# A change to a kernel

A Trainium2 kernel in raw Bass. Each change is traced through the code before it is run; then its result is given, and at the end why.

## The inputs

From the reference program:

~~~python
kernel_name = 'mk_flamingo_gated_d2_seqx_r2_d0c4ad'
~~~

The reference program's inputs, by name, type and shape:

~~~text
x: float32 [4, 1024, 1024]
ctx_2048: float32 [4, 1024, 1024]
g_xattn: float32 [2]
g_ffn: float32 [2]
L0_ffn_weight: float32 [1024, 1024]
L0_ffn_norm_weight: float32 [1024]
L1_ffn_router_w: float32 [1024, 8]
L1_ffn_Wa: float32 [8, 1024, 128]
L1_ffn_Wb: float32 [8, 128, 1024]
~~~

## The kernel

This version passes the check below. Parts that the changes do not touch are left out, as marked.

~~~python
from contextlib import ExitStack
import concourse.bass as bass
from concourse import mybir
P = 128
B, S, D = 4, 1024, 1024
TILES = B * S // P
PER_BATCH = S // P
KB = D // P
HALF = 512
E, RANK = 8, 128
HEAD_ROWS = 128
FP8_MAX, ACT_EPS, W_EPS = 448.0, 1e-4, 1e-6
LN_EPS, RMS_EPS = 1e-5, 1e-6
QP, SCALE_EPS = 127.0, 1e-5
NORM_EPS = 1e-12
AMP = 256.0
W_AMP = 2.0 ** 15
PROB_AMP = 1024.0
HID_SHRINK = 2.0 ** -12
ROUND_INT = 1.5 * 2.0 ** 23
ROUND_FP8 = 1.5 * 2.0 ** 20
STEP_FP8 = 2.0 ** 20
FP8_MIN_NORMAL = 2.0 ** -6
EXP_MASK = 0x7F80
SPLIT7 = 2.0 ** 17 + 1.0
TINY = 1e-17
F32, F16, BF16 = mybir.dt.float32, mybir.dt.float16, mybir.dt.bfloat16
U32, U16 = mybir.dt.uint32, mybir.dt.uint16
ALU = mybir.AluOpType
ACT = mybir.ActivationFunctionType
AX = mybir.AxisListType
ds = bass.ds
FIRST, LAST = -10, TILES + 1
C_ABS, C_ROUND, C_FILL, C_MAX = 10, 9, 8, 19
PREP = 24
X_RING, C_RING = 7, 12
# ... lines 37 to 42 stand in the diff
X_EARLY = 2
PREP_TILES = (25, 26, 27)
FILL = 2.0 ** 8
class Signal:
    def __init__(self, sem, per):
        self.sem, self.per = sem, per
    def at(self, tile, k=None, shift=0):
        return tile * self.per + (self.per * shift + (self.per if k is None else k))
def flamingo_two_layers(nc, x, ctx_in, g_xattn, g_ffn, w0, gamma, router_w, wa, wb, out):
    x_rows = x.rearrange("b s d -> (b s) d")
    c_rows = ctx_in.rearrange("b s d -> (b s) d")
    c_columns = ctx_in.rearrange("b (s r) (k q) -> b k s r q", s=GROUPS, k=KB)
    c_sets = ctx_in.rearrange("b (s r) (k q) -> b r s k q", s=GROUPS, k=KB)
    o_rows = out.rearrange("b s d -> (b s) d")
    x1_rows = nc.dram_tensor("x1_scratch", (B * S, D), F32, kind="Internal").ap()
    def rows(t, tile):
        return t[ds(tile * P, P), :]
    with ExitStack() as stack:
        def sb(name, shape, dt=F32):
            return stack.enter_context(nc.sbuf_tensor(name, shape, dt))
        def signal(name, per=1):
            return Signal(stack.enter_context(nc.semaphore(name)), per)
        def signals(name, n, per=1):
            return [signal(f"{name}{i}", per) for i in range(n)]
        tern = sb("tern", [P, KB, D], F16)
        wa_both = sb("wa_both", [P, 2, KB, D], F16)
        wa_hi, wa_lo = wa_both[:, 0], wa_both[:, 1]
        wb_hi, wb_lo = sb("wb_hi", [P, E, D], F16), sb("wb_lo", [P, E, D], F16)
        probs = sb("probs", [P, 2 * KB * D], F16)
        arena = [None, None] + [sb(f"arena{i}", [P, KB * D], F16) for i in range(2, 4)]
        slot = [sb(f"slot{i}", [P, D]) for i in range(14)]
        gamma_b = sb("gamma_b", [P, D])
        rw_hl = sb("rw_hl", [P, KB, 2 * E], F16)
        gate_in, gate = sb("gate_in", [P, 4]), sb("gate", [P, 4])
        neg_half, neg_one = sb("neg_half", [P, TILES]), sb("neg_one", [P, 1])
        half_pow = sb("half_pow", [P, 2])
        head_tab = sb("head_tab", [P, TILES, 3])
        row_tab = sb("row_tab", [P, TILES, 2])
        row_ab = sb("row_ab", [P, TILES])
# ... lines 82 to 122 left out
        BK = PER_BATCH * KB
        own_block, csafe = slot[13][:, HALF:HALF + BK], slot[13][:, HALF + BK:HALF + 2 * BK]
        cjunk = slot[13][:, HALF + 2 * BK:HALF + 3 * BK]
        cam = slot[13][:, HALF + 3 * BK:HALF + 3 * BK + 2 * PER_BATCH].rearrange("p (b i) -> p b i", b=2)
        diag = slot[13][:, D - 2 * P:D].bitcast(F16).rearrange("p (b n) -> p b n", b=2)
        cham, crh, cbm, crb = small(PER_BATCH), small(PER_BATCH), small(), small()
# ... lines 129 to 136 left out
        ea, ec, eden, erec = (small(TILES) for i in range(4))
# ... lines 138 to 178 left out
        cf_d, cf_k, cf_diag, cf_tab = signal("cf_d", 12), signal("cf_k", 2), signal("cf_diag", 2), signal("cf_tab", 4)
        c_a, c_s, c_u, c_q = (signal(f"c_{n}") for n in ("a", "s", "u", "q"))
        c_fill, c_out = signal("c_fill", 2), signal("c_out", 2)
# ... lines 182 to 186 left out
        mm1, e_x1, x1_out, e_st, e_sq, e_max = (signal("mm1"), signal("e_x1"), signal("x1_out", 16), signal("e_st"),
                                                signal("e_sq"), signal("e_max"))
        st_in, st_red = signals("st_in", 2, 16), signal("st_red")
        s0_in, s0_red, gamma_in = signal("s0_in", 16), signal("s0_red"), signal("gamma_in", 16)
        wf_dve, wf_pe, wf_pool = signal("wf_dve"), signal("wf_pe"), signal("wf_pool")
        wf_root = signal("wf_root")
        wp_in, w_n, w_clip, w_tern, w_turned = (signals("wp_in", 2, 48), signal("w_n"), signal("w_clip"), signal("w_tern"),
                                                signal("w_turned", 16))
        w_hi_set, w_lo_set = signal("w_hi_set", 2), signal("w_lo_set", 2)
        g_pool, g_dve, g_pe, go = signal("g_pool"), signal("g_dve"), signal("g_pe"), signal("go")
        xa_in, s2_y, s2_qt, s2_mm, s2_x2 = (signals("xa_in", 3, 16), signal("s2_y", 3), signal("s2_qt", 16),
                                            signal("s2_mm"), signal("s2_x2"))
        l3_st, l3_p, l3_t, l3_hi, l3_lo = (signal("l3_st", 3), signal("l3_p", 3), signal("l3_t"), signal("l3_hi"),
                                           signal("l3_lo"))
        kx_in, k_hi, k_lo, k_turned = signal("kx_in", 16), signal("k_hi"), signal("k_lo"), signal("k_turned", 16)
        s_sc, s_mx, s_nb, s_exp, s_ri = (signal("s_sc", 8), signal("s_mx", 8), signal("s_nb", 8),
                                         signal("s_exp", 8), signal("s_ri", 16))
        s_ph, s_pl, s_pv, s_x3 = signal("s_ph", 8), signal("s_pl", 8), signal("s_pv", 2), signal("s_x3", 2)
        s_pt = signal("s_pt0", 16 * KB // 2), signal("s_pt1", 16 * KB // 2)
        l4_st, l4_p, l4_n, l4_t, l4_hi, l4_lo = (signal("l4_st", 3), signal("l4_p", 3), signal("l4_n", 4),
                                                 signal("l4_t"), signal("l4_hi"), signal("l4_lo"))
        m_turned, r_mm, r_d, r_exp, r_comb = (signal("m_turned", 16), signal("r_mm"), signal("r_d", 11),
                                              signal("r_exp"), signal("r_comb", 2))
        h_mm, h_s, h_hi, h_lo, h_turned = (signal("h_mm", 2), signal("h_s", 2), signal("h_hi", 2), signal("h_lo", 2),
                                           signal("h_turned", 16))
        h_part = signals("h_part", 2, 32)
        o_mm, o_x4, o_out = signal("o_mm", 2), signal("o_x4", 2), signal("o_out", 16)
        block = stack.enter_context(nc.Block())
        def weight_tile(kind, r):
            if kind == 0:
                return w0[ds(r * P, P), :]
            if kind == 1:
                return wa[:, ds(r * P, P), :].rearrange("e k r -> k e r")
            return wb[ds(r, 1), :, :].rearrange("e r n -> (e r) n")
        def weight_slot(t, kind):
            return t.rearrange("p (e r) -> p e r", e=E) if kind == 1 else t
        def after(eng, sig, tile, k=None):
            if tile >= 0:
                eng.wait_ge(sig.sem, sig.at(tile, k))
# ... lines 226 to 232 stand in the diff
            return start <= m < TILES
        def load_c_rows(eng, m, r):
            b, i = divmod(m, PER_BATCH)
            ring = c_in[m % C_RING]
            eng.dma_start(C[m % C_RING][:, r * P:(r + 1) * P], c_sets[b, i * CHUNK + r]).then_inc(ring.sem, 16)
        def load_c_columns(eng, m, count, k, sig):
            b, i = divmod(m, PER_BATCH)
            at = m % C_RING
            if at == C_RING - 1:
                ring, first = slot[4][:], 0
            else:
                ring, first = (tern, wb_hi, wb_lo)[at // 4][:].rearrange("p e n -> p (e n)").bitcast(F32), at % 4
            dst = ring[k::KB, first * D:(first + count) * D].rearrange("p (r q) -> p r q", q=P)
            src = c_columns[b, k][:, i * CHUNK:(i + count) * CHUNK]
            eng.dma_start(dst, src).then_inc(sig.sem, 16)
        def c_loaded(eng, m):
            for g, (first, count) in enumerate(C_GROUPS):
                if first <= m < first + count:
                    eng.wait_ge(c0_in[g].sem, c0_in[g].at(0))
                    return
            if C_PAIRS.get(m, 1) == 0:
                m -= 1
            earlier = [k for k in range(C_RING, m) if k % C_RING == m % C_RING and C_PAIRS.get(k, 1)]
            eng.wait_ge(c_in[m % C_RING].sem, c_in[m % C_RING].at(len(earlier)))
        @block.sync
        def _(sp):
            def load_c(m):
                count = C_PAIRS.get(m, 1)
                if count == 0:
                    return
                after(sp, c_q, m + count - 1 - C_RING)
                if count == 2:
                    for k in range(KB):
                        load_c_columns(sp, m, count, k, c_in[m % C_RING])
                else:
                    for r in range(CHUNK):
                        load_c_rows(sp, m, r)
            for n in range(X_EARLY):
                sp.dma_start(XP[n], rows(x_rows, n)).then_inc(x_in[n].sem, 16)
# ... lines 272 to 280 left out
                if n >= X_RING:
                    sp.wait_ge(x1_out.sem, x1_out.at(n - X_RING))
                    sp.wait_ge(e_sq.sem, e_sq.at(n - X_RING))
                sp.dma_start(XP[n % X_RING], rows(x_rows, n)).then_inc(x_in[n % 2].sem, 16)
            def load_stat(t):
                kind, r = divmod(t, KB)
                after(sp, st_red, t - 2)
                sp.dma_start(weight_slot(WST[t % 2][:], kind + 1), weight_tile(kind + 1, r)).then_inc(st_in[t % 2].sem, 16)
            def load_sum(t):
                if t == 0:
                    sp.wait_ge(gsq.sem, 1)
                after(sp, s0_red, t - 1)
                if t < KB:
                    sp.dma_start(gamma_b[:], weight_tile(0, t)).then_inc(s0_in.sem, 16)
                else:
                    sp.dma_start(gamma_b[:], gamma.partition_broadcast(P)).then_inc(gamma_in.sem, 16)
            def load_prep(r):
                if r < 2:
                    sp.wait_ge(st_red.sem, st_red.at(2 * KB - 1))
                    sp.wait_ge(c_q.sem, c_q.at(TILES - 1))
                else:
                    sp.wait_ge(w_lo_set.sem, w_lo_set.at(r - 2))
                    sp.wait_ge(w_tern.sem, w_tern.at(r - 2))
                if r == KB // 2 + 1:
                    sp.wait_ge(x1_out.sem, x1_out.at(PREP_TILES[-1]))
                    sp.wait_ge(e_sq.sem, e_sq.at(PREP_TILES[-1]))
                for kind in range(3):
                    sp.dma_start(weight_slot(raw(kind, r), kind), weight_tile(kind, r)).then_inc(wp_in[r % 2].sem, 16)
            def turn_x(n):
                sp.wait_ge(x_hi.sem, x_hi.at(n))
                sp.wait_ge(x_lo.sem, x_lo.at(n))
                after(sp, mm1, n - 2)
                for i in range(2):
                    sp.dma_start_transpose(blocks(XT[n % 2][i]), XHL[n % 2][i]).then_inc(x_turned[n % 2].sem, 16)
            def turn_w0(r):
                sp.wait_ge(w_tern.sem, w_tern.at(r))
                sp.dma_start_transpose(tern[:, :, r * P:(r + 1) * P], W0T).then_inc(w_turned.sem, 16)
            def store_x1(n):
                sp.wait_ge(e_x1.sem, e_x1.at(n))
# ... lines 320 to 327 stand in the diff
                if is_c(j + C_MAX + 1, C_RING):
# ... lines 329 to 334 stand in the diff
                    turn_w0(j - PREP)
                if is_x(j - 1):
                    store_x1(j - 1)
                if SUM_FROM - 1 <= j < SUM_FROM + KB:
                    load_sum(j - SUM_FROM + 1)
                for r in range(KB):
                    late = 1 if r % 2 and r > KB // 2 else 2
                    if j == PREP - late + r:
                        load_prep(r)
            sp.wait_ge(x1_out.sem, x1_out.at(TILES - 1))
            for n in range(3):
                sp.dma_start(X2[n][:], rows(x1_rows, n)).then_inc(xa_in[n].sem, 16)
            sp.wait_ge(w_lo_set.sem, w_lo_set.at(KB - 1))
            sp.dma_start(KX[:], rows(c_rows, 0)).then_inc(kx_in.sem, 16)
            sp.wait_ge(go.sem, 1)
            def load_k(n):
                after(sp, k_lo, n - 1)
                sp.dma_start(KX[:], rows(c_rows, n)).then_inc(kx_in.sem, 16)
            def load_x1(n):
                if n >= 3:
                    sp.wait_ge(s_x3.sem, s_x3.at(n - 3))
                sp.dma_start(X2[n % 3][:], rows(x1_rows, n)).then_inc(xa_in[n % 3].sem, 16)
            def store_last(h):
                cols = slice(h * HALF, (h + 1) * HALF)
                sp.wait_ge(o_x4.sem, o_x4.at(TILES - 1, h + 1))
                sp.dma_start(rows(o_rows, TILES - 1)[:, cols], X3[(TILES - 1) % 2][:, cols]).then_inc(o_out.sem, 16)
            def turn_hidden_half(n, h):
                sp.wait_ge(h_hi.sem, h_hi.at(n, h + 1))
                sp.wait_ge(h_lo.sem, h_lo.at(n, h + 1))
                after(sp, o_mm, n - 1)
                for part in range(2):
                    first = part * KB + h * KB // 2
                    sp.dma_start_transpose(blocks(HT)[:, first:first + KB // 2], T42[:, first * P:(first + KB // 2) * P])\
                      .then_inc(h_part[h].sem, 16)
            def store_out(n):
                sp.wait_ge(o_x4.sem, o_x4.at(n))
                sp.dma_start(rows(o_rows, n), X3[n % 2]).then_inc(o_out.sem, 16)
            def turn_quantised(n):
                sp.wait_ge(s2_y.sem, s2_y.at(n))
# ... lines 374 to 397 left out
            for n in range(-2, TILES + 2):
# ... lines 399 to 415 left out
                if before and n - 2 < TILES - 1:
# ... lines 417 to 426 left out
            for h in range(2):
                turn_hidden_half(TILES - 1, h)
            for h in range(2):
                store_last(h)
            sp.wait_ge(o_out.sem, o_out.at(TILES))
        @block.gpsimd
        def _(pool):
# ... lines 434 to 463 left out
            def c_tables(b):
                heads = slice(b * PER_BATCH, (b + 1) * PER_BATCH)
                pool.wait_ge(cf_d.sem, cf_d.at(b, 8))
# ... lines 467 to 495 left out
            for n in range(X_EARLY):
                x_rstd(n)
            for n in range(X_EARLY):
                x_round(n)
            for n in range(X_EARLY):
                x_low(n)
            for j in range(FIRST, LAST + 1):
                if is_c(j + C_ROUND):
                    c_round(j + C_ROUND)
                if is_x(j + 4) and j + 4 >= X_EARLY:
                    x_rstd(j + 4)
                if is_x(j + 2) and j + 2 >= X_EARLY:
# ... lines 508 to 512 left out
                if j in TABLE_STEPS:
                    c_tables((j + C_ABS) // PER_BATCH)
# ... lines 515 to 518 left out
                if j == TILES - 1:
                    row_norms(0, 0, TILES - 2)
            row_norms(1, TILES - 2, 2)
# ... lines 522 to 551 left out
            for n in range(-1, TILES + 1):
# ... lines 553 to 580 left out
        def _(act):
# ... lines 582 to 602 left out
            def c_abs(m):
                b, i = divmod(m, PER_BATCH)
                if i == 0:
                    act.wait_ge(cf_k.sem, cf_k.at(b))
                after(act, c_q, m - 2)
                act.activation(CSTEP[m % 2], C[m % C_RING], ACT.Abs, scale=cstep[:, b % 2:b % 2 + 1]).then_inc(c_a.sem, 1)
            def c_evict(m, half):
                b, i = divmod(m, PER_BATCH)
                act.wait_ge(c_fill.sem, c_fill.at(m, half + 1))
                if i == 0:
                    after(act, mm1, (b - 1) * PER_BATCH - 1)
                r = i * CHUNK + half * HALF_CHUNK
                act.activation(w_out[b % 2][:, :, :, r:r + HALF_CHUNK], filled, ACT.Identity, scale=1.0 / FILL)\
                   .then_inc(c_out.sem, 1)
            def x1_square(n):
                act.wait_ge(e_st.sem, e_st.at(n))
                after(act, e_max, n - 1)
                act.activation(SQ, XP[n % X_RING], ACT.Square, bias=row_tab[:, n, 0:1],
                               accum_out=row_tab[:, n, 1:2]).then_inc(e_sq.sem, 1)
            def weight_high(r):
                act.wait_ge(wp_in[r % 2].sem, wp_in[r % 2].at(r // 2))
                if r >= KB // 2:
                    act.wait_ge(w_lo_set.sem, w_lo_set.at(KB // 2 - 1))
                act.activation(raw(0, r), raw(0, r), ACT.Identity, scale=winv[:]).then_inc(w_n.sem, 1)
                act.activation(wa_hi[:, r, :], raw(1, r), ACT.Identity, scale=wamp[:, 0:1]).then_inc(w_hi_set.sem, 1)
                act.activation(wb_hi[:, r, :], raw(2, r), ACT.Identity, scale=wamp[:, 1:2]).then_inc(w_hi_set.sem, 1)
            def weight_stat(t):
                act.wait_ge(st_in[t % 2].sem, st_in[t % 2].at(t // 2))
                act.activation(WST[t % 2][:], WST[t % 2][:], ACT.Square, accum_out=wst[:, KB + t:KB + t + 1])\
                   .then_inc(st_red.sem, 1)
            for n in range(X_EARLY):
                centre(n)
            for n in range(X_EARLY):
                x_scale(n)
            for n in range(X_EARLY):
                x_high(n)
            for j in range(FIRST, LAST + 1):
                if j == -5:
                    act.wait_ge(const_in.sem, 48)
                    act.activation(gate[:], gate_in[:], ACT.Tanh).then_inc(gates.sem, 1)
                    act.activation(GSQ[:], gamma_b[:], ACT.Square).then_inc(gsq.sem, 1)
                if j == PREP:
# ... lines 645 to 651 stand in the diff
                if is_x(j + 2) and j + 2 >= X_EARLY:
                    x_scale(j + 2)
                if is_c(j + C_FILL):
                    c_evict(j + C_FILL, 0)
                if is_x(j + 4) and j + 4 >= X_EARLY:
                    centre(j + 4)
                if is_c(j + C_FILL):
# ... lines 659 to 665 stand in the diff
                if is_x(j - 1):
                    x1_square(j - 1)
            act.wait_ge(go.sem, 1)
            def key_high(n):
                act.wait_ge(kx_in.sem, kx_in.at(n))
                act.activation(KHL[n % 2][0], KX[:], ACT.Identity, scale=head_tab[:, n, 0:1]).then_inc(k_hi.sem, 1)
            def exp(n, c):
                act.wait_ge(s_mx.sem, s_mx.at(n, c + 1))
                act.activation(nbias[c % 2][:], nmx[c % 2][:], ACT.Identity, scale=head_tab[:, n, 1:2]).then_inc(s_nb.sem, 1)
                act.wait_ge(s_nb.sem, s_nb.at(n, c + 1))
                if c >= 2:
                    act.wait_ge(s_pl.sem, s_pl.at(n, c - 1))
                else:
                    after(act, s_pl, n - 1, KB - 1 + c)
                act.activation(PF[c % 2], sc[:, c % 2, :], ACT.Exp, bias=nbias[c % 2][:], scale=head_tab[:, n, 1:2],
                               accum_out=rsum[c % 2][:]).then_inc(s_exp.sem, 1)
            def prob_high(n, c):
                act.wait_ge(s_ri.sem, s_ri.at(n, 2 * c + 2))
                chunks = s_pt[c % 2]
                if n > 0 or c >= 2:
                    act.wait_ge(chunks.sem, chunks.at(n, 16 * (c // 2)))
                act.activation(PH[c % 2], PF[c % 2], ACT.Identity, scale=rinv[c % 2][:]).then_inc(s_ph.sem, 1)
            def query_full(n):
                act.wait_ge(l3_p.sem, l3_p.at(n))
                after(act, s2_y, n)
                act.activation(T3[:], X2[n % 3][:], ACT.Identity, bias=nb3[:], scale=rs3[:]).then_inc(l3_t.sem, 1)
            def query_high(n):
                act.wait_ge(l3_t.sem, l3_t.at(n))
                after(act, s_sc, n - 2)
                act.copy(QHL[n % 2][0], T3[:]).then_inc(l3_hi.sem, 1)
            def rows_full(n):
                act.wait_ge(l4_p.sem, l4_p.at(n))
                act.activation(T4[:], X3[n % 2], ACT.Identity, bias=nb4[:], scale=rs4[:]).then_inc(l4_t.sem, 1)
            def rows_high(n):
                act.wait_ge(l4_t.sem, l4_t.at(n))
                after(act, h_turned, n - 1)
                act.copy(T4HL[0], T4[:]).then_inc(l4_hi.sem, 1)
            def router_exp(n):
                act.wait_ge(r_d.sem, r_d.at(n, 5))
# ... lines 705 to 710 left out
            for n in range(-1, TILES + 1):
# ... lines 712 to 714 left out
                if nxt:
                    key_high(n + 1)
                if cur:
                    prob_high(n, 0)
                    exp(n, 1)
                if nxt:
                    query_full(n + 1)
                if cur:
                    prob_high(n, 1)
                if nxt:
                    query_high(n + 1)
                if cur:
                    exp(n, 2)
                if prev:
                    rows_full(n - 1)
                    rows_high(n - 1)
                if cur:
                    prob_high(n, 2)
                    exp(n, 3)
                    prob_high(n, 3)
                    exp(n, 4)
                if prev:
                    router_exp(n - 1)
                if cur:
                    prob_high(n, 4)
                if prev:
                    hidden_high(n - 1, 0)
                if cur:
                    exp(n, 5)
                    prob_high(n, 5)
                    exp(n, 6)
                if prev:
                    hidden_high(n - 1, 1)
                if cur:
                    prob_high(n, 6)
                    exp(n, 7)
                    prob_high(n, 7)
        @block.tensor
        def _(pe):
# ... lines 754 to 760 stand in the diff
                if half == 0:
                    pe.wait_ge(c_q.sem, c_q.at(m))
# ... lines 763 to 770 stand in the diff
                        pe.wait_ge(wf_dve.sem, 10)
                else:
                    pe.wait_ge(c_out.sem, c_out.at(m, 1))
                for i in range(HALF_CHUNK):
                    r = half * HALF_CHUNK + i
                    mm = pe.matmul(fills[:, 2 * i * P:2 * (i + 1) * P], CQ[m % 2][:, r * P:(r + 1) * P], diag[:, b % 2, :],
                                   start=True, stop=True)
                mm.then_inc(c_fill.sem, 1)
            def product(j, ks):
                w = j // PER_BATCH % 2
                hi, lo = XT[j % 2]
                for k in ks:
                    cols = slice(k * P, (k + 1) * P)
                    for lhs, rhs, start, stop in ((hi, w_hi[w], k == 0, False), (hi, w_lo[w], False, False),
                                                  (lo, w_hi[w], False, k == KB - 1)):
                        for h in range(2):
                            mm = pe.matmul(sc[:, j % 2, h * HALF:(h + 1) * HALF], lhs[:, cols],
                                           rhs[:, k, h * HALF:(h + 1) * HALF], start=start, stop=stop)
                return mm
            c_spread_max(0)
            for j in range(FIRST, TILES):
                if is_c(j + C_FILL):
                    fill(j + C_FILL, 0)
                if is_x(j):
                    if j % PER_BATCH == 0:
                        pe.wait_ge(c_out.sem, c_out.at(j + PER_BATCH - 1))
                    pe.wait_ge(x_turned[j % 2].sem, x_turned[j % 2].at(j // 2))
                    after(pe, e_x1, j - 2)
                    product(j, range(KB // 2))
                if is_c(j + C_FILL):
# ... lines 801 to 808 stand in the diff
                    pe.wait_ge(c_out.sem, c_out.at(j + C_FILL))
                    pe.transpose(w_turn, wfin[:], ident).then_inc(wf_pe.sem, 1)
                if j == PREP - 2:
                    pe.wait_ge(wf_dve.sem, 8)
                    pe.wait_ge(c_out.sem, c_out.at(j + C_FILL))
                    pe.transpose(w_spread, wide[0:4, :], ident[0:4, 0:4]).then_inc(wf_pe.sem, 1)
            pe.wait_ge(g_dve.sem, 3)
            pe.transpose(g_turn, gmax[:], ident).then_inc(g_pe.sem, 1)
            pe.wait_ge(g_dve.sem, 5)
            pe.transpose(g_spread, wide[0:1, :], ident[0:1, 0:1]).then_inc(g_pe.sem, 1)
            pe.wait_ge(go.sem, 1)
            def three_pass_half(a, h, l_hi, l_lo, r_hi, r_lo, ks=range(KB)):
                cols = slice(h * HALF, (h + 1) * HALF)
                for k in ks:
                    lhs_hi, lhs_lo = l_hi[:, k * P:(k + 1) * P], l_lo[:, k * P:(k + 1) * P]
                    pe.matmul(accs[:, a, :], lhs_hi, r_hi[:, k, cols], start=k == 0, stop=False)
                    pe.matmul(accs[:, a, :], lhs_hi, r_lo[:, k, cols], start=False, stop=False)
                    mm = pe.matmul(accs[:, a, :], lhs_lo, r_hi[:, k, cols], start=False, stop=k == KB - 1)
                return mm
            def scores(n, c):
                if c == 0:
                    pe.wait_ge(l3_hi.sem, l3_hi.at(n))
                    pe.wait_ge(l3_lo.sem, l3_lo.at(n))
                    pe.wait_ge(k_hi.sem, k_hi.at(n))
                    pe.wait_ge(k_lo.sem, k_lo.at(n))
                if c >= 2:
                    pe.wait_ge(s_exp.sem, s_exp.at(n, c - 1))
                else:
                    after(pe, s_exp, n - 1, KB - 1 + c)
                q, k = QHL[n % 2], KHL[n % 2]
                for i, j, start, stop in ((0, 0, True, False), (0, 1, False, False), (1, 0, False, True)):
                    for h in range(2):
                        mm = pe.matmul(sc[:, c % 2, h * HALF:(h + 1) * HALF], q[i][:, c * P:(c + 1) * P],
                                       k[j][:, h * HALF:(h + 1) * HALF], start=start, stop=stop)
                mm.then_inc(s_sc.sem, 1)
            def values(n, h, ks):
                if ks[0] == 0:
                    for chunks in s_pt:
                        pe.wait_ge(chunks.sem, chunks.at(n, 32 * (h + 1)))
# ... lines 848 to 869 left out
            def router(n):
                pe.wait_ge(m_turned.sem, m_turned.at(n))
                after(pe, s2_x2, min(n + 2, TILES - 1))
# ... lines 873 to 887 left out
            def output(n, h, ks):
                if ks[0] == 0:
# ... lines 890 to 892 left out
                    else:
                        after(pe, s2_x2, min(n + 3, TILES - 1))
# ... lines 895 to 902 left out
            for n in range(-1, TILES + 1):
# ... lines 904 to 937 left out
            pe.wait_ge(h_s.sem, h_s.at(TILES - 1, 1))
            output_last(0, early)
            pe.wait_ge(o_x4.sem, o_x4.at(TILES - 2))
# ... lines 941 to 945 left out
        def _(dve):
# ... lines 947 to 970 left out
            def c_add(m):
                b, i = divmod(m, PER_BATCH)
# ... lines 973 to 1015 left out
            def c_max(m):
                b, i = divmod(m, PER_BATCH)
# ... lines 1018 to 1020 left out
            def c_widest(b):
                dve.wait_ge(ca_max.sem, ca_max.at(PER_BATCH * (b + 1) - 1))
# ... lines 1023 to 1026 left out
            def c_factors(b):
                i = b % 2
                dve.wait_ge(cf_spread.sem, cf_spread.at(b))
                after(dve, cf_tab, b - 1)
                dve.tensor_reduce(csafe.rearrange("p (n k) -> p n k", k=KB),
                                  c_spread.rearrange("p (n h k) -> p n k h", h=2, k=KB), AX.X, ALU.max).then_inc(cf_d.sem, 1)
                dve.wait_ge(cf_d.sem, cf_d.at(b, 1))
                dve.tensor_scalar(csafe, csafe, W_EPS, None, ALU.max).then_inc(cf_d.sem, 1)
                dve.wait_ge(cf_d.sem, cf_d.at(b, 2))
                dve.tensor_tensor_reduce(out=cjunk, in0=csafe, in1=own_block, scale=1.0, scalar=0.0, op0=ALU.mult,
                                         op1=ALU.max, accum_out=cown[:]).then_inc(cf_d.sem, 1)
                dve.wait_ge(cf_d.sem, cf_d.at(b, 3))
                dve.reciprocal(crec[:], cown[:]).then_inc(cf_d.sem, 1)
                dve.wait_ge(cf_d.sem, cf_d.at(b, 4))
                dve.tensor_scalar(crk[:, i:i + 1], crec[:], FP8_MAX, None, ALU.mult).then_inc(cf_k.sem, 1)
                dve.tensor_scalar(cstep[:, i:i + 1], crec[:], FP8_MAX * STEP_FP8, None, ALU.mult).then_inc(cf_k.sem, 1)
                dve.tensor_reduce(cham[:], csafe.rearrange("p (n k) -> p n k", k=KB), AX.X, ALU.max).then_inc(cf_d.sem, 1)
                dve.tensor_reduce(cbm[:], csafe, AX.X, ALU.max).then_inc(cf_d.sem, 1)
                dve.wait_ge(cf_d.sem, cf_d.at(b, 6))
                dve.reciprocal(crh[:], cham[:]).then_inc(cf_d.sem, 1)
                dve.reciprocal(crb[:], cbm[:]).then_inc(cf_d.sem, 1)
                dve.wait_ge(cf_d.sem, cf_d.at(b, 8))
                dve.tensor_scalar(cdq[:], cown[:], crb[:], W_AMP / FP8_MAX, ALU.mult, ALU.mult).then_inc(cf_d.sem, 1)
                dve.wait_ge(cf_d.sem, cf_d.at(b, 9))
                dve.scalar_tensor_tensor(out=ct2[:], in0=cdq[:], scalar=SPLIT7, in1=cdq[:], op0=ALU.mult,
                                         op1=ALU.subtract).then_inc(cf_d.sem, 1)
                dve.wait_ge(cf_d.sem, cf_d.at(b, 10))
                dve.scalar_tensor_tensor(out=cdh[:], in0=cdq[:], scalar=SPLIT7, in1=ct2[:], op0=ALU.mult,
                                         op1=ALU.subtract).then_inc(cf_d.sem, 1)
                dve.wait_ge(cf_d.sem, cf_d.at(b, 11))
                dve.tensor_tensor(cdl[:], cdq[:], cdh[:], ALU.subtract).then_inc(cf_d.sem, 1)
                dve.wait_ge(cf_d.sem, cf_d.at(b, 12))
                turned = ident.rearrange("p (s k) -> p k s", k=KB)
                after(dve, c_fill, (b - 1) * PER_BATCH - 1)
                for part, col in enumerate((cdh, cdl)):
                    dve.tensor_scalar(diag[:, i, part * P:(part + 1) * P].rearrange("p (k s) -> p k s", k=KB), turned,
                                      col[:], FILL, ALU.mult, ALU.mult).then_inc(cf_diag.sem, 1)
                dve.wait_ge(cf_diag.sem, cf_diag.at(b))
            def finish_x1(n):
                b, i = n // PER_BATCH, n % 2
                dve.wait_ge(mm1.sem, mm1.at(n))
                if n % PER_BATCH == 0:
# ... lines 1069 to 1104 left out
                dve.reciprocal(winvs[:], wam[:]).then_inc(wf_dve.sem, 1)
            def router_split():
                dve.wait_ge(wf_pool.sem, 5)
                dve.tensor_scalar(rw_hl[:, :, 0:E], rw_raw, wamp[:, 2:3], None, ALU.mult).then_inc(wf_dve.sem, 1)
                dve.wait_ge(wf_dve.sem, 11)
                dve.scalar_tensor_tensor(out=rw_hl[:, :, E:2 * E], in0=rw_raw, scalar=wamp[:, 2:3],
                                         in1=rw_hl[:, :, 0:E], op0=ALU.mult, op1=ALU.subtract).then_inc(wf_dve.sem, 1)
            def ternary_round(r):
                dve.wait_ge(w_n.sem, w_n.at(r))
                w = raw(0, r)
                dve.tensor_scalar(w, w, 1.0, -1.0, ALU.min, ALU.max).then_inc(w_clip.sem, 1)
                dve.wait_ge(w_clip.sem, w_clip.at(r))
                after(dve, w_turned, r - 1)
                dve.tensor_scalar(W0T, w, ROUND_INT, ROUND_INT, ALU.add, ALU.subtract).then_inc(w_tern.sem, 1)
            def weight_low(r):
                dve.wait_ge(w_hi_set.sem, w_hi_set.at(r))
                for kind, t, hi, col in ((1, wa_lo, wa_hi, 0), (2, wb_lo, wb_hi, 1)):
                    dve.scalar_tensor_tensor(out=t[:, r, :], in0=raw(kind, r), scalar=wamp[:, col:col + 1], in1=hi[:, r, :],
                                             op0=ALU.mult, op1=ALU.subtract).then_inc(w_lo_set.sem, 1)
            dve.wait_ge(ids.sem, 4)
            dve.tensor_reduce(own_block.rearrange("p (n k) -> p n k", k=KB),
                              ident.rearrange("p (n h k) -> p n k h", h=2, k=KB), AX.X, ALU.max).then_inc(blocked.sem, 1)
            for n in range(X_EARLY):
                x_stats(n)
            for n in range(X_EARLY):
                x_max(n)
                x_safe(n)
                x_recip(n)
                x_factor(n)
                for part in range(3):
                    x_split(n, part)
            for n in range(X_EARLY):
                x_mask(n)
                x_step(n)
                x_add(n)
            for m in range(PER_BATCH):
                c_max(m)
            dve.wait_ge(blocked.sem, 1)
            c_widest(0)
# ... lines 1144 to 1150 stand in the diff
                if j == PREP - 1:
                    weight_factors()
                if j == PREP:
                    router_split()
                if next_x:
                    x_safe(j + 2)
                if is_c(j + C_ROUND):
                    c_step(j + C_ROUND)
                if next_x:
                    x_recip(j + 2)
                    x_split(j + 2, 0)
                    x_factor(j + 2)
# ... lines 1163 to 1168 stand in the diff
                    ternary_round(j - PREP - 1)
                    weight_low(j - PREP - 1)
                if is_x(j + 4) and j + 4 >= X_EARLY:
                    x_stats(j + 4)
                if is_x(j - 2):
                    if j == 2:
                        dve.wait_ge(gsq.sem, 1)
                    x1_max(j - 2)
                if next_x:
                    x_mask(j + 2)
                    x_step(j + 2)
                    x_add(j + 2)
                if is_x(j - 1):
                    finish_x1(j - 1)
                if is_x(j + 3) and j + 3 >= X_EARLY:
                    x_max(j + 3)
                for m in maxima_of(j):
                    c_max(m)
                if SUM_FROM <= j < SUM_FROM + KB:
                    weight_sum(j - SUM_FROM)
                if j + 1 in TABLE_STEPS:
                    c_widest((j + 1 + C_ABS) // PER_BATCH)
                if j == STAT_STEPS - 1:
                    weight_sums()
            dve.tensor_scalar(eden[:], row_tab[:, :, 1], (1.0 + RMS_EPS) / D, RMS_EPS * LN_EPS, ALU.mult,
                              ALU.add).then_inc(g_dve.sem, 1)
            dve.wait_ge(g_dve.sem, 1)
            dve.reciprocal(erec[:], eden[:]).then_inc(g_dve.sem, 1)
            dve.wait_ge(g_dve.sem, 2)
            dve.wait_ge(e_max.sem, e_max.at(TILES - 1))
            dve.tensor_tensor_reduce(out=eden[:], in0=row_ab[:], in1=erec[:], scale=1.0, scalar=0.0, op0=ALU.mult,
                                     op1=ALU.max, accum_out=gmax[:]).then_inc(g_dve.sem, 1)
            dve.wait_ge(g_pe.sem, 1)
            dve.tensor_reduce(gone[0:1, :], g_turn, AX.X, ALU.max).then_inc(g_dve.sem, 1)
            dve.wait_ge(g_pool.sem, 5)
            dve.tensor_scalar(wide[0:1, :], ones[0:1, :], groot[0:1, :], None, ALU.mult).then_inc(g_dve.sem, 1)
            dve.wait_ge(g_pe.sem, 2)
            dve.tensor_scalar(gsc[:], g_spread, SCALE_EPS, None, ALU.max).then_inc(g_dve.sem, 1)
            dve.wait_ge(g_dve.sem, 6)
            dve.reciprocal(ginv[:], gsc[:]).then_inc(g_dve.sem, 1)
            dve.wait_ge(g_dve.sem, 7)
            dve.tensor_scalar(gq[:], ginv[:], QP, None, ALU.mult).then_inc(g_dve.sem, 1)
            dve.wait_ge(g_dve.sem, 8)
            dve.tensor_scalar(row_tab[:, :, 1], ec[:], gq[:], None, ALU.mult).then_inc(g_dve.sem, 1)
            dve.tensor_scalar(c2col[:], gsc[:], wgate[:], None, ALU.mult).then_inc(g_dve.sem, 1)
            dve.wait_ge(g_dve.sem, 10)
# ... lines 1215 to 1217 left out
            dve.wait_ge(x1_out.sem, x1_out.at(TILES - 1))
# ... lines 1219 to 1265 left out
            def route(n):
                k = [0]
                def step(ins):
# ... lines 1269 to 1273 left out
                step(dve.tensor_copy(lg0[:], accs[:, ACC_R, E:2 * E]))
                step(dve.tensor_tensor(lg1[:], accs[:, ACC_R, 0:E], lg0[:], ALU.add))
                step(dve.tensor_scalar(lgt[:], lg1[:], n4[:], rcol[:], ALU.mult, ALU.mult))
                step(dve.max(top8[:], lgt[:]))
                step(dve.tensor_scalar(lneg[:], top8[:, 0:1], -1.0, None, ALU.mult))
                step(dve.max_index(place[:], top8[:], lgt[:]))
                step(dve.tensor_copy(placef[:], place[:]))
                step(dve.tensor_scalar(lone[:], experts[:], placef[:, 0:1], None, ALU.is_equal))
                step(dve.scalar_tensor_tensor(out=lmask[:], in0=experts[:], scalar=placef[:, 1:2], in1=lone[:],
                                              op0=ALU.is_equal, op1=ALU.add))
                dve.wait_ge(r_exp.sem, r_exp.at(n))
                step(dve.tensor_tensor(lpick[:], lexp[:], lmask[:], ALU.mult))
                step(dve.tensor_reduce(lsum[:], lpick[:], AX.X, ALU.add))
# ... lines 1287 to 1301 left out
            def finish_x4(n, h):
# ... lines 1303 to 1305 left out
                bank = ((ACC_O0, ACC_O1) if n < TILES - 1 else (ACC_H0, ACC_O1))[h]
                dve.scalar_tensor_tensor(out=x[:, cols], in0=accs[:, bank, :], scalar=ocol[:], in1=x[:, cols],
                                         op0=ALU.mult, op1=ALU.add).then_inc(o_x4.sem, 1)
            for n in range(-2, TILES + 2):
# ... lines 1310 to 1385 left out
~~~

## The check

Each version is built for the chip and then run in the instruction-level simulator with its race detector on. The run must end, and the outputs must be finite and agree with the reference within bounds. A version can fail by a data race, a semaphore race, a deadlock, NaN or inf, wrong values, a read of memory that it has not written, or a refusal by the build. The simulator fills memory that was never written with NaN and refuses most reads of bytes that still belong to an earlier tile.

## Change 1, to the kernel above

~~~diff
--- before.py
+++ after.py
@@ -37,6 +37,8 @@
 GROUPS, GROUP_ROWS, CHUNK = 16, 64, 8
 HALF_CHUNK = CHUNK // 2
 TABLE_STEPS = tuple(PER_BATCH * b - C_ABS for b in range(1, B))
+SPREAD_STEPS = {-2: 1, PER_BATCH * 2 - C_ABS - 1: 2, PER_BATCH * 3 - C_ABS - 1: 3}
+EARLY_MAX = {8: -10, 9: -9, 10: -8, 11: -7, 12: -6, 13: -5, 14: -4, 15: -3, 16: -2, 17: -1}
 C_GROUPS = ((0, 4), (4, 2), (6, 2), (8, 3), (11, 1))
 C_PAIRS = {12: 2, 13: 0, 14: 2, 15: 0}
 STAT_STEPS, SUM_FROM = 21, 13
@@ -226,7 +228,7 @@
         def is_x(n):
             return 0 <= n < TILES
         def maxima_of(j):
-            return [m for m in range(PER_BATCH, TILES) if j == (m - C_MAX + 1 if m < 2 * PER_BATCH else m - C_MAX)]
+            return [m for m in range(PER_BATCH, TILES) if j == EARLY_MAX.get(m, m - C_MAX)]
         def stats_of(j):
             return [t for t in range(2 * KB) if t * STAT_STEPS // (2 * KB) == j]
         def is_c(m, start=0):
@@ -320,8 +322,6 @@
                 sp.dma_start(rows(x1_rows, n), XP[n % X_RING]).then_inc(x1_out.sem, 16)
             load_x(2)
             load_x(3)
-            for n in range(X_EARLY):
-                turn_x(n)
             for j in range(FIRST, LAST + 1):
                 if is_x(j + 5) and j + 5 > 3:
                     load_x(j + 5)
@@ -329,6 +329,9 @@
                     load_c(j + C_MAX + 1)
                 for t in stats_of(j + 1):
                     load_stat(t)
+                if j == -5:
+                    for n in range(X_EARLY):
+                        turn_x(n)
                 if is_x(j + 1) and j + 1 >= X_EARLY:
                     turn_x(j + 1)
                 if PREP <= j < PREP + KB:
@@ -645,7 +648,7 @@
                     act.wait_ge(wf_pool.sem, 5)
                     act.wait_ge(mm1.sem, mm1.at(PREP - 1))
                     act.wait_ge(c_q.sem, c_q.at(TILES - 1))
-                if j < 0 and is_c(j + C_ABS):
+                if j < -2 and is_c(j + C_ABS):
                     c_abs(j + C_ABS)
                 if is_x(j + 1) and j + 1 >= X_EARLY:
                     x_high(j + 1)
@@ -659,7 +662,7 @@
                     c_evict(j + C_FILL, 1)
                 for t in stats_of(j):
                     weight_stat(t)
-                if j >= 0 and is_c(j + C_ABS):
+                if j >= -2 and is_c(j + C_ABS):
                     c_abs(j + C_ABS)
                 if PREP <= j < PREP + KB:
                     weight_high(j - PREP)
@@ -754,7 +757,9 @@
             pe.wait_ge(ids.sem, 4)
             def c_spread_max(b):
                 pe.wait_ge(cf_wide.sem, cf_wide.at(b))
-                after(pe, c_out, PER_BATCH * b - C_ABS - 1 + C_FILL)
+                if b > 0:
+                    step = [j for j, batch in SPREAD_STEPS.items() if batch == b][0]
+                    pe.wait_ge(c_out.sem, c_out.at(step + C_FILL))
                 pe.transpose(c_spread, wide, ident).then_inc(cf_spread.sem, 1)
             def fill(m, half):
                 b, i = divmod(m, PER_BATCH)
@@ -763,8 +768,8 @@
                     after(pe, c_out, m - 1)
                     if i == 0:
                         pe.wait_ge(cf_diag.sem, cf_diag.at(b))
-                    if m - C_FILL in TABLE_STEPS:
-                        pe.wait_ge(cf_d.sem, cf_d.at((m - C_FILL + C_ABS) // PER_BATCH, 1))
+                    if m - C_FILL - 1 in SPREAD_STEPS:
+                        pe.wait_ge(cf_d.sem, cf_d.at(SPREAD_STEPS[m - C_FILL - 1], 1))
                     if m - C_FILL == PREP - 2:
                         pe.wait_ge(wf_dve.sem, 6)
                     if m - C_FILL == PREP - 1:
@@ -801,8 +806,8 @@
                     fill(j + C_FILL, 1)
                 if is_x(j):
                     product(j, range(KB // 2, KB)).then_inc(mm1.sem, 1)
-                if j + 1 in TABLE_STEPS:
-                    c_spread_max((j + 1 + C_ABS) // PER_BATCH)
+                if j in SPREAD_STEPS:
+                    c_spread_max(SPREAD_STEPS[j])
                 if j == PREP - 3:
                     pe.wait_ge(wf_dve.sem, 4)
                     pe.wait_ge(wf_root.sem, 1)
@@ -1144,7 +1149,7 @@
             c_factors(0)
             for j in range(FIRST, LAST + 1):
                 next_x = is_x(j + 2) and j + 2 >= X_EARLY
-                if j in TABLE_STEPS:
+                if j in TABLE_STEPS[1:]:
                     c_factors((j + C_ABS) // PER_BATCH)
                 if j == PREP - 2:
                     weight_widest()
@@ -1163,6 +1168,8 @@
                     x_split(j + 2, 1)
                 if is_c(j + C_ROUND):
                     c_add(j + C_ROUND)
+                if j == TABLE_STEPS[0]:
+                    c_factors(1)
                 if next_x:
                     x_split(j + 2, 2)
                 if PREP < j <= PREP + KB:
~~~

### Trace

1. The diff, hunk by hunk.
 - Constants: adds `SPREAD_STEPS` and `EARLY_MAX`. `TABLE_STEPS` is (-2, 6, 14); `SPREAD_STEPS` is {-2: 1, 5: 2, 13: 3}.
 - `maxima_of`: changes the step of some `c_max` tiles (DVE, C ring, `ca_max`).
 - SP: `turn_x(0)` and `turn_x(1)` move from before the loop to j = -5 (XHL, XT, `x_turned`).
 - ACT, two hunks: `c_abs(8)` and `c_abs(9)`, steps j = -2 and -1, move from the step's start to after the evictions.
 - PE `c_spread_max`: the wait on `c_out` uses the step table (`c_spread` in PSUM, `cf_spread`).
 - PE `fill`: the tile that waits on `cf_d` follows `SPREAD_STEPS`.
 - PE loop: the step at which `c_spread_max` is issued.
 - DVE, two hunks: `c_factors(1)` moves from the start of j = -2 to after `c_add(7)`.

2. `maxima_of`. The old rule for m = 8..15 was m - 18, giving -10..-3, and `EARLY_MAX` gives the same. For m = 16 it was -3 and is now -2; for 17 it was -2 and is now -1; 18 stays at -1. At j = -1 the list is [17, 18], still ascending. Is the data loaded? `load_c(16)` is issued at j = -4 after `c_q(4)`, and `load_c(17)` at j = -3 after `c_q(5)`. A later reader is no worse. `c_widest(1)` at the end of j = -3 waits on `ca_max.at(15)` = 16, and `c_max(15)` stands before it in the same DVE step. The refill of slot 4 by tile 28 waits on `c_q(16)`, which belongs to step 7. This closes.

3. SP move. `turn_x(n)` waits on `x_hi.at(n)` and `x_lo.at(n)`, produced in the ACT and Pool preludes (`x_high`, `x_low` for n < 2). `after(sp, mm1, n - 2)` is void for n = 0, 1. Before j = -5, SP now issues `load_c(12)` at j = -8 (waits `c_q(1)`) and `load_c(14)` at j = -6 (waits `c_q(3)`). Those come from loop steps -8 and -6 of the C pipeline, none of which needs `x_turned`. The first consumer is `product(0)` at j = 0, through `x_turned[0].at(0)`. Both transposes come from SP, one stream, so the two-stream corruption of the Trainium skill's DMA page is not added. This closes.

4. PSUM guards around `c_spread`. Can a fill overlap the transpose or its DVE read? At j = -2, PE issues `fill(6,0)`, `fill(6,1)`, then `c_spread_max(1)`, which waits on `c_out.at(-2 + 8)` = at(6) = 14, both halves evicted. Next is `fill(7,0)` at j = -1: 7 - 8 - 1 = -2 is in `SPREAD_STEPS`, so it waits on `cf_d.at(1, 1)` = 13, the first reduce over `c_spread`. For batch 2, step 5 waits on `c_out.at(13)`, and `fill(14,0)` waits on `cf_d.at(2,1)` = 25. For batch 3, step 13 waits on at(21), and `fill(22,0)` on 37. These bracket the accesses, so a bank collision is closed.

5. ACT move. Before, `c_abs(8)` at the start of j = -2 waited on `cf_k.at(1)`. With the spread now also at j = -2, that place would stand before `c_evict(6)`. The move puts it after `c_evict(6, 1)`, so `c_abs(8)` does not stand in front of `c_out(6)`. At j = -1, `c_step(8)` on DVE needs `c_abs(8)`, issued earlier on ACT. No cycle passes through `c_abs` itself.

6. DVE move and its C dependencies. At j = -2, DVE runs `c_step(7)`, `c_add(7)`, then `c_factors(1)`, which begins with `dve.wait_ge(cf_spread.sem, cf_spread.at(b))`. `c_abs(7)` ran on ACT at j = -3 under the `j < -2` branch, and Pool's `c_round(7)` leads its step. So `c_add(7)` gets through and DVE stands on `cf_spread` = 2.

7. What does `cf_spread` = 2 need? PE's `c_spread_max(1)` needs `c_out` = 14, so `c_evict(6, 1)`. ACT's order at j = -2 is: `c_evict(6,0)`; then `if is_x(j + 4) and j + 4 >= X_EARLY: centre(j + 4)`, which is `centre(2)` since 2 >= 2; then `c_evict(6,1)`; then `c_abs(8)`. Question: does `centre(2)` need anything behind DVE's `c_factors(1)`?

8. On DVE, `x_stats(j + 4)` = `x_stats(2)` stands at j = -2 below `x_split` and `ternary_round`, hence after the moved `c_factors(1)`. The prelude issues `x_stats` only for n = 0, 1. The bodies of `centre`, `x_rstd` and `x_stats` are left out. The printed schedule places `x_stats(n)`, `x_rstd(n)` and `centre(n)` all at step n - 4 and `x_max(n)` at n - 3, the order of a layer norm whose row statistics feed the centring. The printed twin does this: `x1_square` waits on `e_st` and takes `row_tab[:, n, 0:1]` as bias.

9. Following that dependence: DVE `c_factors(1)` waits for PE `c_spread_max(1)`; PE waits for `c_out` = 14; ACT reaches `c_evict(6,1)` only past `centre(2)`; `centre(2)` waits for the statistics of tile 2; `x_stats(2)` is behind `c_factors(1)`. The Trainium skill's PSUM page gives ScalarE and VectorE strict FIFO queues, so nothing passes the blocked instruction. The cycle is closed.

10. Did the earlier version have it? Its spread was at j = -3 with `c_out.at(5)`. At j = -3, j + 4 = 1 fails `>= X_EARLY`, so no `centre` stood between the evictions. For batch 2, the spread at j = 5 needs evictions of step 5, behind `centre(9)`; `x_stats(9)` is in DVE step 5, before `c_factors(2)` at step 6. Only batch 1 now puts spread and factors in one step.

11. The remaining place: Pool's `c_tables(1)` at j = -2 waits on `cf_d.at(1, 8)` = 20 and would stall with the rest. The diag write before `fill(8,0)` is still guarded by `cf_diag.at(1)`.

12. Weighing: maxima, transposes and bank guards hold. The cycle in step 9 is independent of timing, provided `centre` consumes what `x_stats` writes, which the printed order indicates but no printed body states. The forecast is a deadlock at j = -2, with DVE, PE and ACT each waiting on the next.

Verdict before the run: it deadlocks (chance of passing: 22 in 100).

### Result

The version deadlocked.

~~~text
DeadlockException: Deadlock detected!
simulate(): machine quiescent with 14 timeline(s) still parked — deadlock:
  Core 0: ACT waits for DVE, DVE waits for PE, PE waits for ACT.
  Core 0: ACT is stuck at I-4583 (Activation, kernel.py:595): x_st (Sem138) is 8 and must be >= 11. DVE I-18640 (BNStats, kernel.py:953) would add 1, but comes 19 instructions after I-18610, where DVE is stuck; 119 more instructions would add to it.
  Core 0: DVE is stuck at I-18610 (EventSemaphore, just before kernel.py:1036): cf_spread (Sem125) is 1 and must be >= 2. PE I-8421 (Matmult, kernel.p
~~~

## Trying a fix

Step 9 found it. `x_st` at 8, needing 11, is `centre(2)` waiting for `x_stats(2)`, the message's `BNStats`; `cf_spread` at 1, needing 2, is `c_factors(1)`. The PE entry is cut. The moved call must follow `x_stats(2)`, keeping it in step -2.

~~~diff
--- before.py
+++ after.py
@@ -1169,6 +1169,4 @@
                 if is_c(j + C_ROUND):
                     c_add(j + C_ROUND)
-                if j == TABLE_STEPS[0]:
-                    c_factors(1)
                 if next_x:
                     x_split(j + 2, 2)
@@ -1178,4 +1176,6 @@
                 if is_x(j + 4) and j + 4 >= X_EARLY:
                     x_stats(j + 4)
+                if j == TABLE_STEPS[0]:
+                    c_factors(1)
                 if is_x(j - 2):
                     if j == 2:
~~~

`x_stats(2)` now issues before VectorE waits on `cf_spread`, so `centre(2)`, `c_evict(6, 1)` and `c_spread_max(1)` can run in turn. `c_factors(1)` still precedes `c_max(16)` and the next `c_step(8)`, and no semaphore count changes. The risk is a left-out wait in `x_stats`, or a race from the changed maxima or turns that the deadlock hid. Both look less likely than a pass. Chance of passing: 83 in 100.

The patched version passed the check.

The pass confirms that the cycle is gone and that no check fires behind it (not run on a chip). The patch cures the fault and keeps `c_factors(1)` in step -2. That `x_st` belongs to `centre(2)` and `x_stats(2)` is inferred from the message and the printed order, since both bodies are left out. "The moved call must follow `x_stats(2)`" is too strong: `centre(j + 4)` placed behind `c_evict(j + C_FILL, 1)` would break the printed chain too, untested.

## Why change 1 failed

The deciding rule is each engine's program order plus its waits, read from the code; the Trainium skill's PSUM page gives ScalarE and VectorE strict FIFO queues. Before the change, `c_spread_max(1)` ran at j = -3, where no `centre` separates the evictions. The same waits would never be met on a chip, so the failing version would hang there too (not run).

The trace in hindsight. The forecast was right, and by the real cause: steps 7 to 9 hold and decide it. Steps 8 and 9 rested on left-out bodies, inferring from schedule order that `centre` needs `x_stats`; the message supports that with a wait of ACT on `x_st` that a DVE BNStats behind the blocked wait would advance, and the pass agrees. No second fault was named and none showed; the patched version keeps the moved maxima, transposes and bank guards.

To carry over. When one side of a cross-engine handshake is moved, list each engine's order around its new place and check that nothing the moved wait depends on, through any engine, needs an instruction placed behind that wait, especially at the first trip where a guarded call such as `centre(j + 4)` becomes active.
